# A change to a kernel

A Trainium2 kernel in raw Bass. Each change is traced through the code before it is run; then its result is given, and at the end why.

## The inputs

From the reference program:

~~~python
kernel_name = 'mk_xattn_ffn_d1_seqx_r8_d9a661'
~~~

The reference program's inputs, by name, type and shape:

~~~text
x: float32 [2, 512, 128]
ctx_1024: float32 [2, 32, 128]
L0_xattn_Wq: float32 [128, 128]
L0_xattn_Wk: float32 [128, 128]
L0_xattn_Wv: float32 [128, 128]
L0_xattn_Wo: float32 [128, 128]
L0_xattn_bo: float32 [128]
L0_ffn_centroids: float32 [8, 128]
L0_ffn_gamma: float32 [8, 128]
L0_ffn_beta: float32 [8, 128]
L0_ffn_W1: float32 [8, 512, 128]
L0_ffn_b1: float32 [8, 512]
L0_ffn_W2: float32 [8, 128, 512]
L0_ffn_b2: float32 [8, 128]
~~~

## The kernel

This version passes the check below. Parts that the changes do not touch are left out, as marked.

~~~python
from contextlib import ExitStack
import concourse.bass as bass
from concourse import mybir
F32 = mybir.dt.float32
BF16 = mybir.dt.bfloat16
I32 = mybir.dt.int32
ALU = mybir.AluOpType
ACT = mybir.ActivationFunctionType
X = mybir.AxisListType.X
P = 128
B, T, D = 2, 512, 128
TB = T // P
NT = B * TB
KV = 32
H, HD = 16, 8
HC = P // KV
C = H // HC
E, F = 8, 512
FC = F // P
EPS = 1e-5
SCALE = float(HD) ** -0.5
NEG = -1e37
NS = NT + E - 1
ROW = D + 3
LANES = 4
WARM = 5
VW = HC * HD + HC
YW = D + E
STOK = (0, 1, 5)
NOBODY = 4096
PA = dict(wk=0, ctx=128, wv=192, wq=320)
PA_W = 448
PB = dict(wo=0, wot=128, cen=256, gam=264, bet=272, b1=280, bo=312)
PB_W = 313
CF = dict(ident=0, gap=128, center=136, hmask=264, vmask=280, ones=312, desc=316, code=324, expert=332, slot=340, row=356)
CF_W = 357
CB = dict(ident=0, before=128, ones=256, spread=384, causal=896, lane=1024)
CB_W = 1152
def xattn_moe(nc, x, xt, pa, pb, cf, cb, b2, w1, w2, out):
    rows = nc.dram_tensor("token_rows", [B * T, ROW], F32, kind="Internal").ap()
# ... lines 41 to 44 left out
    with ctx:
        def sb(name, shape, dt=F32):
            return ctx.enter_context(nc.sbuf_tensor(name, shape, dt))
        def sem(name):
            return ctx.enter_context(nc.semaphore(name))
# ... lines 50 to 52 left out
        pbs = sb("pbs", [P, PB_W])
        cfs = sb("cfs", [P, CF_W])
        cbw = sb("cbw", [P, CB_W], mybir.dt.uint16)
        cbs = cbw[:, :].bitcast(BF16)
        b2s = sb("b2s", [1, E * D])
        w1s = sb("w1s", [P, E, F])
        w2s = sb("w2s", [P, E, FC * D])
        b2b = sb("b2b", [P, E, D])
        b1t = pbs[:, PB["b1"]:PB["b1"] + E * FC].rearrange("p (e c) -> p e c", e=E)
        ident = cfs[:, 0:P]
        identb = cbs[:, 0:P]
        identc = cfs[:, 0:YW]
# ... lines 65 to 77 left out
        xnt = sb("xnt", [P, NT * P])
# ... lines 79 to 82 left out
        rden = sb("rden", [P, B, TB * C, HC])
        o = sb("o", [P, B, T])
        ot = sb("ot", [P, B, T])
        st2 = sb("st2", [P, NT, 6])
        mv2 = sb("mv2", [P, NT, 2])
        u2 = sb("u2", [P, B, 2, TB])
        sd2 = sb("sd2", [P, B, 2, TB])
        r2 = sb("r2", [P, B, 2, TB])
# ... lines 91 to 94 left out
        oh = sb("oh", [P, NT + 1, E], BF16)
        pay = sb("pay", [P, NT, ROW])
        cnt = sb("cnt", [P, 2, E], I32)
        onesf = sb("onesf", [P, E])
        end = sb("end", [P, 2, E])
        mine = sb("mine", [P, NT, E])
        rank = sb("rank", [P, NT], I32)
        low = sb("low", [P, NT], I32)
        high = sb("high", [P, NT], I32)
        row_oh = sb("row_oh", [P, NT, P], BF16)
        base = sb("base", [P, NT, E])
        first_slot = sb("first_slot", [P, NT])
# ... lines 107 to 123 left out
        fin = sb("fin", [P, NS, D])
        ps = ctx.enter_context(nc.psum_tensor("ps", [P, 8, 512], F32))
        def sems(names):
            return [sem(n) for n in names.split()]
        s_x = [sem(f"s_x{b}") for b in range(B)]
        s_pa, s_pb, s_cf, s_cb, s_xt, s_b2, s_w1, s_w2 = sems("s_pa s_pb s_cf s_cb s_xt s_b2 s_w1 s_w2")
        s_blank, s_const, s_bcast, s_ctx4, s_kt, s_kblk, s_v4p, s_v4, s_vones = sems(
            "s_blank s_const s_bcast s_ctx4 s_kt s_kblk s_v4p s_v4 s_vones")
        s_cent, s_cents, s_woc, s_wocs, s_m, s_ms, s_xb = sems("s_cent s_cents s_woc s_wocs s_m s_ms s_xb")
        s_ve, s_sd, s_xn, s_xnt, s_xnts = sems("s_ve s_sd s_xn s_xnt s_xnts")
        s_stok, s_max, s_split, s_nmt, s_nmts = sems("s_stok s_max s_split s_nmt s_nmts")
        s_st, s_exp, s_pv, s_o, s_ot, s_ots, s_y = sems("s_st s_exp s_pv s_o s_ot s_ots s_y")
        s_oh, s_u2, s_sd2, s_nmr, s_paya, s_z, s_rank, s_row_oh, s_tile_oh, s_ids, s_idx, s_etab, s_written = sems(
            "s_oh s_u2 s_sd2 s_nmr s_paya s_z s_rank s_row_oh s_tile_oh s_ids s_idx s_etab s_written")
        s_zl = [sem(f"s_zl{j}") for j in range(LANES)]
        s_zt, s_zts, s_w1c, s_h, s_hs, s_hts, s_f, s_fb, s_fin, s_t2, s_out = sems(
            "s_zt s_zts s_w1c s_h s_hs s_hts s_f s_fb s_fin s_t2 s_out")
        s_dve = sem("s_dve")
        CREDIT = 2
        block = ctx.enter_context(nc.Block())
        @block.sync
        def _(sp):
            sp.dma_start(xs[:, 0:TB, :], x_tiles[0]).then_inc(s_x[0], 16)
            sp.dma_start(cfs[:, :], cf).then_inc(s_cf, 16)
            sp.dma_start(xs[:, TB:, :], x_tiles[1]).then_inc(s_x[1], 16)
            sp.dma_start(pbs[:, :], pb).then_inc(s_pb, 16)
            sp.dma_start(xts[:, :], xt).then_inc(s_xt, 16)
            sp.dma_start(cbw[:, :], cb).then_inc(s_cb, 16)
            sp.dma_start(b2s[:, :], b2).then_inc(s_b2, 16)
            sp.dma_start(w1s[:, :, :], w1).then_inc(s_w1, 16)
            sp.dma_start(w2s[:, :, :], w2).then_inc(s_w2, 16)
            for b in range(B):
                sp.wait_ge(s_paya, b + 1)
                sp.wait_ge(s_z, b + 1)
                sp.dma_start(row_tiles[b], pay[:, b * TB:(b + 1) * TB, :]).then_inc(s_written, 16)
        @block.gpsimd
        def _(pool):
            nc.gpsimd.memset(tiny[:, :], 1.0).then_inc(s_const, 1)
            nc.gpsimd.memset(oh[:, NT, :], 0.0)
            nc.gpsimd.memset(onesf[:, :], 1.0).then_inc(s_const, 1)
            pool.wait_ge(s_pa, 16)
            for b in range(B):
                c0 = PA["ctx"] + b * KV
                last = nc.gpsimd.tensor_copy(ctx4[:, b, :, :],
                                             pas[:, c0:c0 + KV].unsqueeze(1).to_broadcast([P, HC, KV]))
            last.then_inc(s_ctx4, 1)
            pool.wait_ge(s_cf, 16)
            nc.gpsimd.tensor_copy(v4[:, :, :, HC * HD:].rearrange("p b c h -> p (b c) h"),
                                  cfs[:, CF["ones"]:CF["ones"] + HC].unsqueeze(1).to_broadcast([P, B * C, HC])
                                  ).then_inc(s_vones, 1)
            nc.gpsimd.memset(zl[:, :, :], 0.0).then_inc(s_blank, 1)
            pool.wait_ge(s_b2, 16)
            nc.gpsimd.partition_broadcast(b2b[:, :, :].rearrange("p e d -> p (e d)"), b2s[0:1, :],
                                          channels=P).then_inc(s_bcast, 1)
            pool.wait_ge(s_blank, 1)
            pool.wait_ge(s_idx, 1)
            pool.wait_ge(s_written, 16 * B)
            def gather(n):
                if n >= LANES:
                    pool.wait_ge(s_zl[n % LANES], 16 * (n // LANES))
                    pool.wait_ge(s_zt, n - LANES + 1)
                    pool.wait_ge(s_t2, n - LANES + 1)
                nc.gpsimd.indirect_dma_start(
                    out=zl[:, n % LANES, :], out_offset=None,
                    in_=rows, in_offset=bass.IndirectOffsetOnAxis(ap=idx[:, n:n + 1], axis=0),
                    bounds_check=B * T - 1, oob_is_err=False).then_inc(s_zl[n % LANES], 16)
            def send(n):
                pool.wait_ge(s_fin, n + 1)
                nc.gpsimd.indirect_dma_start(
                    out=out_rows, out_offset=bass.IndirectOffsetOnAxis(ap=idx[:, n:n + 1], axis=0),
                    in_=fin[:, n, :], in_offset=None, bounds_check=B * T - 1, oob_is_err=False).then_inc(s_out, 16)
            for n in range(NS + 6):
                if n < NS:
                    gather(n)
                if n >= 6:
                    send(n - 6)
            pool.wait_ge(s_out, 16 * NS)
        @block.scalar
        def _(act):
            act.dma_start(pas[:, :], pa).then_inc(s_pa, 16)
            act.wait_ge(s_const, 1)
            nc.scalar.activation(tiny[:, 1:2], tiny[:, 0:1], ACT.Sqrt)
            def std(b):
                act.wait_ge(s_ve, b + 1)
                t = slice(b * TB, (b + 1) * TB)
                nc.scalar.activation(sd[:, t], ve[:, t], ACT.Sqrt).then_inc(s_sd, 1)
            std(0)
            act.wait_ge(s_cent, 1)
            nc.scalar.copy(cfs[:, CF["gap"]:CF["gap"] + E], ps[:, 0, 0:E]).then_inc(s_cents, 1)
            act.wait_ge(s_m, 1)
            nc.scalar.copy(ms[:, 0, :], ps[:, 6, :]).then_inc(s_ms, 1)
            act.wait_ge(s_xnt, 1)
            nc.scalar.copy(xnt[:, 0:T], ps[:, 2, :]).then_inc(s_xnts, 1)
            act.wait_ge(s_woc, 1)
            nc.scalar.copy(pbs[:, PB["cen"]:PB["cen"] + E], ps[:, 1, 0:E]).then_inc(s_wocs, 1)
            std(1)
            act.wait_ge(s_m, 2)
            nc.scalar.copy(ms[:, 1, :], ps[:, 7, :]).then_inc(s_ms, 1)
            act.wait_ge(s_xnt, 2)
            nc.scalar.copy(xnt[:, T:], ps[:, 3, :]).then_inc(s_xnts, 1)
            act.wait_ge(s_xt, 16)
            act.wait_ge(s_pb, 16)
            nc.scalar.activation(xts[:, :], xts[:, :], ACT.Identity, bias=pbs[:, PB["bo"]:PB["bo"] + 1]
                                 ).then_inc(s_xb, 1)
            nc.scalar.activation(tiny[:, 2:3], tiny[:, 0:1], ACT.Exp)
            for b in range(B):
                for c in range(C):
                    act.wait_ge(s_st, b * C + c + 1)
                    nc.scalar.activation(pt[:, b, c, :], ps[:, 2 + c % 2, :], ACT.Exp, scale=SCALE).then_inc(s_exp, 1)
            nc.scalar.activation(tiny[:, 1:2], tiny[:, 0:1], ACT.Sqrt)
            for b in range(B):
                act.wait_ge(s_ot, b + 1)
                nc.scalar.copy(ot[:, b, :], ps[:, b, :]).then_inc(s_ots, 1)
                act.wait_ge(s_u2, b + 1)
                nc.scalar.activation(sd2[:, b, :, :], u2[:, b, :, :], ACT.Sqrt).then_inc(s_sd2, 1)
                yb = 6 if b == 0 else 2
                act.wait_ge(s_nmr, b + 1)
                for k in range(TB):
                    last = nc.scalar.activation(pay[:, b * TB + k, 0:D],
                                                ps[:, yb + k // 2, (k % 2) * 256:(k % 2) * 256 + D], ACT.Identity,
                                                scale=r2[:, b, 1, k:k + 1], bias=nmr[:, b, k:k + 1])
                last.then_inc(s_z, 1)
            nc.scalar.activation(tiny[:, 3:4], tiny[:, 0:1], ACT.Sigmoid)
            act.wait_ge(s_etab, 1)
            act.wait_ge(s_w1, 16)
            def stage(n, par, lane, seen, e, later=True):
                if later:
                    act.wait_ge(s_h, n - 1)
                nc.scalar.copy(w1c[:, par, :], w1s[:, bass.ds(e, 1), :].rearrange("p a n -> p (a n)")
                               ).then_inc(s_w1c, 1)
                act.wait_ge(s_zl[lane], seen * 16 + 16)
                zrow = zl[:, lane, :]
                nc.scalar.activation(alpha[:, bass.ds(n, 1)], zrow[:, D + 2:D + 3], ACT.Sigmoid)
                nc.scalar.activation(t2[:, bass.ds(n, 1), :].rearrange("p a n -> p (a n)"), zrow[:, 0:D], ACT.Identity,
                                     scale=zrow[:, D:D + 1], bias=zrow[:, D + 1:D + 2]).then_inc(s_t2, 1)
            def relu(n, par):
                act.wait_ge(s_hs, n + 1 + CREDIT)
                act.wait_ge(s_f, n + 1)
                nc.scalar.activation(hts[:, par, :], hs[:, par, :], ACT.Relu).then_inc(s_hts, 1)
            regs = [act.alloc_register(name=f"act_end{k}") for k in range(3)]
            act.load(regs[0:2], etab[0:1, 0:2])
            act.load(regs[2:3], etab[0:1, NS - 1:NS])
            e_end = [act.snap(r, min_val=0, max_val=E - 1) for r in regs]
            for n in range(2):
                stage(n, n, n, 0, e_end[n], later=False)
            regs = [act.alloc_register(name=f"act_expert{k}") for k in range(4)]
            with act.Fori(0, 3) as i:
                act.load(regs, etab[0:1, bass.ds(i * 4 + 2, 4)])
                ee = [act.snap(r, min_val=0, max_val=E - 1) for r in regs]
                for j in range(4):
                    stage(i * 4 + 2 + j, j % 2, (2 + j) % LANES, i + (2 + j) // LANES, ee[j])
# ... lines 275 to 279 left out
        def _(dve):
            chain = [0]
            def ranks(b):
                return ps[:, 0 if b == 0 else 5, 0:TB * E].rearrange("p (t e) -> p t e", e=E)
            def link(ins):
                chain[0] += 1
                ins.then_inc(s_dve, 1)
                dve.wait_ge(s_dve, chain[0])
            def link_both(one, two):
                one.then_inc(s_dve, 1)
                two.then_inc(s_dve, 1)
                chain[0] += 2
                dve.wait_ge(s_dve, chain[0])
            def stats(b):
                dve.wait_ge(s_x[b], 16)
                for t in range(b * TB, (b + 1) * TB):
                    last = nc.vector.bn_stats(st[:, t, :], xs[:, t, :])
                link(last)
                for t in range(b * TB, (b + 1) * TB):
                    last = nc.vector.bn_aggr(mv[:, t, :], st[:, t, :])
                link(last)
                t = slice(b * TB, (b + 1) * TB)
                nc.vector.tensor_scalar(ve[:, t], mv[:, t, 1], EPS, None, ALU.add).then_inc(s_ve, 1)
            def normalise(b):
                dve.wait_ge(s_sd, b + 1)
                link(nc.vector.reciprocal(rs[:, b * TB:(b + 1) * TB], sd[:, b * TB:(b + 1) * TB]))
                for t in range(b * TB, (b + 1) * TB):
                    last = nc.vector.tensor_scalar(xn[:, t, :], xs[:, t, :], mv[:, t, 0:1], rs[:, t:t + 1],
                                                   ALU.subtract, ALU.mult)
                last.then_inc(s_xn, 1)
            def spread_keys(b):
                nc.vector.tensor_tensor(
                    kblk[:, b, :, :], ps[:, 4, b * KV:(b + 1) * KV].unsqueeze(1).to_broadcast([P, H, KV]),
                    cfs[:, CF["hmask"]:CF["hmask"] + H].unsqueeze(2).to_broadcast([P, H, KV]),
                    ALU.mult).then_inc(s_kblk, 1)
            stats(0)
            dve.wait_ge(s_cf, 16)
# ... lines 317 to 322 left out
            for b in range(B):
                nc.vector.tensor_tensor(
                    v4[:, b, :, 0:HC * HD], ps[:, 5, b * P:(b + 1) * P].rearrange("p (c n) -> p c n", c=C),
                    cfs[:, CF["vmask"]:CF["vmask"] + HC * HD].unsqueeze(1).to_broadcast([P, C, HC * HD]),
                    ALU.mult).then_inc(s_v4, 1)
            normalise(1)
            def head_max(b, k):
                n = b * TB + k
                dve.wait_ge(s_stok, n + 1)
                nc.vector.tensor_reduce(nm[:, b, k, :], ps[:, STOK[n % 3], :].rearrange("p (h k) -> p h k", h=H),
                                        X, ALU.max, negate=True).then_inc(s_max, 1)
            def split(b):
                dve.wait_ge(s_max, (b + 1) * TB)
                link(nc.vector.tensor_copy(nm2[:, b, :, 0, :], nm[:, b, :, :]))
                nc.vector.tensor_tensor(nm2[:, b, :, 1, :], nm[:, b, :, :], nm2[:, b, :, 0, :],
                                        ALU.subtract).then_inc(s_split, 1)
            def shift_rows(b):
                dve.wait_ge(s_nmt, b + 1)
                nc.vector.tensor_copy(nmt[:, b, :], ps[0:2 * H, 4, b * (T // 2):(b + 1) * (T // 2)].bitcast(BF16)
                                      ).then_inc(s_nmts, 1)
            for k in range(TB):
                head_max(0, k)
            split(0)
            head_max(1, 0)
            head_max(1, 1)
            shift_rows(0)
            head_max(1, 2)
            head_max(1, 3)
            split(1)
            shift_rows(1)
            for b in range(B):
                dve.wait_ge(s_pv, b + 1)
                pv = ps[:, 4:6, :].rearrange("p a (u n) -> p (a u) n", n=64)
                link(nc.vector.reciprocal(rden[:, b, :, :], pv[:, :, HC * HD:VW]))
                nc.vector.tensor_tensor(
                    o[:, b, :].rearrange("p (u h d) -> p u h d", h=HC, d=HD),
                    pv[:, :, 0:HC * HD].rearrange("p u (h d) -> p u h d", h=HC),
                    rden[:, b, :, :].unsqueeze(3).to_broadcast([P, TB * C, HC, HD]), ALU.mult).then_inc(s_o, 1)
                t = slice(b * TB, (b + 1) * TB)
                yb = 6 if b == 0 else 2
                ys = ps[:, yb:yb + 2, :].rearrange("p a (t n) -> p (a t) n", t=2)
                dve.wait_ge(s_y, b + 1)
                sc = ys[:, :, D:YW]
                descb = desc.unsqueeze(1).to_broadcast([P, TB, E])
                def stats2(k):
                    return nc.vector.bn_stats(st2[:, b * TB + k, :], ys[:, k, 0:D])
                link_both(nc.vector.tensor_reduce(mx[:, t], sc, X, ALU.max), stats2(0))
                link_both(nc.vector.tensor_tensor(top[:, 0, b, :, :], sc,
                                                  mx[:, t].unsqueeze(2).to_broadcast([P, TB, E]), ALU.is_equal),
                          stats2(1))
                link_both(nc.vector.tensor_tensor(top[:, 1, b, :, :], top[:, 0, b, :, :], descb, ALU.mult), stats2(2))
                link_both(nc.vector.tensor_reduce(mx2[:, t], top[:, 1, b, :, :], X, ALU.max), stats2(3))
                nc.vector.tensor_tensor(oh[:, t, :], descb, mx2[:, t].unsqueeze(2).to_broadcast([P, TB, E]),
                                        ALU.is_equal).then_inc(s_oh, 1)
                for k in range(TB):
                    last = nc.vector.bn_aggr(mv2[:, b * TB + k, :], st2[:, b * TB + k, :])
                link(last)
                nc.vector.tensor_scalar(u2[:, b, 0, :], mv2[:, t, 1], EPS, None, ALU.add)
                nc.vector.tensor_scalar(u2[:, b, 1, :], mv2[:, t, 1], 1.0 + EPS, EPS * EPS, ALU.mult,
                                        ALU.add).then_inc(s_u2, 1)
                def norm2():
                    dve.wait_ge(s_sd2, b + 1)
                    link(nc.vector.reciprocal(r2[:, b, :, :], sd2[:, b, :, :]))
                    nc.vector.scalar_tensor_tensor(nmr[:, b, :], mv2[:, t, 0], -1.0, r2[:, b, 1, :], ALU.mult,
                                                   ALU.mult).then_inc(s_nmr, 1)
                def payload():
                    nc.vector.scalar_tensor_tensor(pay[:, t, D], r2[:, b, 0, :], 1.0, sd2[:, b, 1, :], ALU.add,
                                                   ALU.mult)
                    nc.vector.tensor_copy(pay[:, t, D + 1], mv2[:, t, 0])
                    nc.vector.tensor_tensor(pay[:, t, D + 2], r2[:, b, 0, :], mx[:, t], ALU.mult).then_inc(s_paya, 1)
                def own_rank():
                    return nc.vector.tensor_tensor(mine[:, t, :], ranks(b), oh[:, t, :], ALU.mult)
                def whole_rank():
                    with nc.allow_low_precision("whole numbers below 2^11"):
                        return nc.vector.tensor_reduce(rank[:, t], mine[:, t, :], X, ALU.add)
                def row_of():
                    return nc.vector.tensor_scalar(low[:, t], rank[:, t], P - 1, None, ALU.bitwise_and)
                def row_onehot():
                    nc.vector.tensor_tensor(row_oh[:, t, :],
                                            cbs[:, CB["lane"]:CB["lane"] + P].unsqueeze(1).to_broadcast([P, TB, P]),
                                            low[:, t].unsqueeze(2).to_broadcast([P, TB, P]),
                                            ALU.is_equal).then_inc(s_row_oh, 1)
                if b == 0:
                    norm2()
                    payload()
                    dve.wait_ge(s_rank, 1)
                    link(own_rank())
                    link(whole_rank())
                    link(row_of())
                    row_onehot()
            dve.wait_ge(s_rank, 2)
            dve.wait_ge(s_const, 2)
            counts = ps[:, 5, TB * E:(TB + 1) * E]
            link_both(nc.vector.tensor_scalar(cnt[:, 0, :], counts, float(P - 1), None, ALU.add), own_rank())
            link_both(nc.vector.tensor_scalar(cnt[:, 1, :], cnt[:, 0, :], -P, None, ALU.bitwise_and), whole_rank())
            link_both(nc.vector.tensor_tensor_scan(end[:, 0, :], onesf[:, :], cnt[:, 1, :], 0.0, ALU.mult, ALU.add),
                      row_of())
            norm2()
            link_both(nc.vector.tensor_tensor(end[:, 1, :], end[:, 0, :], cnt[:, 1, :], ALU.subtract),
                      nc.vector.tensor_scalar(high[:, :], rank[:, :], -P, None, ALU.bitwise_and))
            row_onehot()
            link(nc.vector.tensor_tensor(base[:, :, :], oh[:, 0:NT, :],
                                         end[:, 1, :].unsqueeze(1).to_broadcast([P, NT, E]), ALU.mult))
            link(nc.vector.tensor_reduce(first_slot[:, :], base[:, :, :], X, ALU.add))
            link(nc.vector.tensor_tensor(tile[:, :], first_slot[:, :], high[:, :], ALU.add))
            link(nc.vector.tensor_tensor(tile_oh[:, :, :], tile[:, :].unsqueeze(2).to_broadcast([P, NT, NS]),
                                         cfs[:, CF["slot"]:CF["slot"] + NS].unsqueeze(1).to_broadcast([P, NT, NS]),
                                         ALU.is_equal))
            nc.vector.tensor_scalar(tile_code[:, 0, :, :], tile_oh[:, :, :], cfs[:, CF["row"]:CF["row"] + 1], None,
                                    ALU.mult)
            nc.vector.tensor_tensor(tile_code[:, 1, :, :], tile_oh[:, :, :],
                                    cfs[:, CF["code"]:CF["code"] + NT].unsqueeze(2).to_broadcast([P, NT, NS]),
                                    ALU.mult).then_inc(s_tile_oh, 1)
            payload()
            S1 = NS + 1
            link(nc.vector.tensor_tensor(ge[:, 0, :, :],
                                         cfs[:, CF["slot"]:CF["slot"] + S1].unsqueeze(2).to_broadcast([P, S1, E]),
                                         end[:, 0, :].unsqueeze(1).to_broadcast([P, S1, E]), ALU.is_ge))
            link(nc.vector.tensor_reduce(es[:, 0, :], ge[:, 0, :, :], X, ALU.add))
            link(nc.vector.tensor_scalar(es[:, 1, :], es[:, 0, :], float(E - 1), None, ALU.min))
            nc.vector.tensor_copy(etab[:, :], es[:, 1, :]).then_inc(s_etab, 1)
            dve.wait_ge(s_ids, 1)
            nc.vector.tensor_scalar(idx[:, :], ps[:, 4, 0:NS], float(NOBODY), None, ALU.add).then_inc(s_idx, 1)
            link(nc.vector.tensor_tensor(ge[:, 1, :, :], es[:, 1, :].unsqueeze(2).to_broadcast([P, S1, E]),
                                         cfs[:, CF["expert"]:CF["expert"] + E].unsqueeze(1).to_broadcast([P, S1, E]),
                                         ALU.is_equal))
            for k, name in ((2, "gam"), (3, "bet")):
                link(nc.vector.tensor_tensor(ge[:, k, :, :], ge[:, 1, :, :],
                                             pbs[:, PB[name]:PB[name] + E].unsqueeze(1).to_broadcast([P, S1, E]),
                                             ALU.mult))
                link(nc.vector.tensor_reduce((gsel if k == 2 else bsel)[:, :], ge[:, k, :, :], X, ALU.add))
            dve.wait_ge(s_bcast, 1)
            nc.vector.engine_nop().then_inc(s_zts, CREDIT)
            nc.vector.engine_nop().then_inc(s_hs, CREDIT)
            nc.vector.engine_nop().then_inc(s_fb, CREDIT)
            def scale_shift(n, par):
                dve.wait_ge(s_zt, n + 1)
                nc.vector.tensor_scalar(zts[:, par, :], ps[:, 6 + par, 0:P], gsel[:, bass.ds(n, 1)],
                                        bsel[:, bass.ds(n, 1)], ALU.mult, ALU.add).then_inc(s_zts, 1)
            def add_bias(n, par, e, later=True):
                dve.wait_ge(s_h, n + 1)
                if later:
                    dve.wait_ge(s_hts, n - 1)
                nc.vector.tensor_tensor(hs[:, par, :].rearrange("p (c n) -> p c n", c=FC),
                                        ps[:, par, :].rearrange("p (c n) -> p c n", c=FC),
                                        b1t[:, bass.ds(e, 1), :].rearrange("p a c -> p (a c)").unsqueeze(2)
                                        .to_broadcast([P, FC, P]), ALU.add).then_inc(s_hs, 1)
            def finish(n, par, e):
                dve.wait_ge(s_f, n + 1 + CREDIT)
                nc.vector.tensor_tensor(fb[:, par, :], ps[:, 4 + par, 0:D],
                                        b2b[:, bass.ds(e, 1), :].rearrange("p a n -> p (a n)"),
                                        ALU.add).then_inc(s_fb, 1)
                dve.wait_ge(s_t2, n + 1)
                dve.wait_ge(s_fb, n + 1 + CREDIT)
                nc.vector.scalar_tensor_tensor(fin[:, bass.ds(n, 1), :].rearrange("p a n -> p (a n)"), fb[:, par, :],
                                               alpha[:, bass.ds(n, 1)],
                                               t2[:, bass.ds(n, 1), :].rearrange("p a n -> p (a n)"),
                                               ALU.mult, ALU.add).then_inc(s_fin, 1)
            regs = [dve.alloc_register(name=f"dve_end{k}") for k in range(2 + NS - 12)]
            dve.load(regs[0:2], etab[0:1, 0:2])
# ... lines 483 to 501 left out
        def _(pe):
            mm = nc.tensor.matmul
            pe.wait_ge(s_pa, 16)
            mm(ps[:, 4, 0:B * KV], pas[:, 0:P], pas[:, PA["ctx"]:PA["ctx"] + B * KV],
               start=True, stop=True).then_inc(s_kt, 1)
            pe.wait_ge(s_cf, 16)
            pe.wait_ge(s_pb, 16)
            mm(ps[:, 0, 0:E], cfs[:, CF["center"]:CF["center"] + P], pbs[:, PB["cen"]:PB["cen"] + E],
               start=True, stop=True).then_inc(s_cent, 1)
            def fold_keys(b):
                pe.wait_ge(s_kblk, b + 1)
                mm(ps[:, 6 + b, :], pas[:, PA["wq"]:PA["wq"] + P], kblk[:, b, :, :].rearrange("p h k -> p (h k)"),
                   start=True, stop=True).then_inc(s_m, 1)
            def turn_x(b):
                pe.wait_ge(s_xn, b + 1)
                for k in range(TB):
                    last = nc.tensor.transpose(ps[:, 2 + b, k * P:(k + 1) * P], xn[:, b * TB + k, :], ident)
                last.then_inc(s_xnt, 1)
# ... lines 520 to 522 left out
            mm(ps[:, 1, 0:E], pbs[:, PB["wo"]:PB["wo"] + P], cfs[:, CF["gap"]:CF["gap"] + E],
               start=True, stop=True).then_inc(s_woc, 1)
            fold_keys(1)
            pe.wait_ge(s_ctx4, 1)
# ... lines 527 to 548 left out
            def shift_cols(b):
                pe.wait_ge(s_split, b + 1)
                for k in range(TB):
                    c0 = b * (T // 2) + k * 64
                    last = nc.tensor.transpose(ps[0:2 * H, 4, c0:c0 + 64].bitcast(BF16),
                                               nm2[:, b, k, :, :].rearrange("p a h -> p (a h)"), identb)
                last.then_inc(s_nmt, 1)
            def scores_t(b, c):
                n = b * C + c
                if n >= 2:
                    pe.wait_ge(s_exp, n - 1)
                pe.wait_ge(s_nmts, b + 1)
                bank = ps[:, 2 + c % 2, :]
                mm(bank, ms[:, b, c * P:(c + 1) * P], xnt[:, b * T:(b + 1) * T], start=True, stop=False)
                mm(bank[:, 0:KV], causal, identb[0:KV, 0:KV], start=False, stop=False)
                mm(bank, cbs[0:2 * H, CB["spread"] + c * P:CB["spread"] + (c + 1) * P], nmt[:, b, :],
                   start=False, stop=True).then_inc(s_st, 1)
            def weigh(b, c):
                pe.wait_ge(s_exp, b * C + c + 1)
                for k in range(TB):
                    u = k * C + c
                    last = mm(ps[:, 4 + u // 8, (u % 8) * 64:(u % 8) * 64 + VW], pt[:, b, c, k * P:(k + 1) * P],
                              v4[:, b, c, :], start=True, stop=True)
                if c == C - 1:
                    last.then_inc(s_pv, 1)
            def y_of(b, k):
                return ps[:, (6 if b == 0 else 2) + k // 2, (k % 2) * 256:(k % 2) * 256 + YW]
            def residual(b):
                for k in range(TB):
                    mm(y_of(b, k), xts[:, (b * TB + k) * P:(b * TB + k + 1) * P], identc, start=k % 2 == 0,
                       stop=False, skip_group_check=True)
            def turn_o(b):
                pe.wait_ge(s_o, b + 1)
                for k in range(TB):
                    last = nc.tensor.transpose(ps[:, b, k * P:(k + 1) * P], o[:, b, k * P:(k + 1) * P], ident)
                last.then_inc(s_ot, 1)
            def project(b):
                pe.wait_ge(s_ots, b + 1)
                for k in range(TB):
                    last = mm(y_of(b, k), ot[:, b, k * P:(k + 1) * P], wo_ext, start=False, stop=True,
                              skip_group_check=True)
                last.then_inc(s_y, 1)
            before = cbs[:, CB["before"]:CB["before"] + P]
            ones = cbs[:, CB["ones"]:CB["ones"] + P]
            def rank_batch_0():
                pe.wait_ge(s_oh, 1)
                out0 = ps[:, 0, 0:TB * E].rearrange("p (t e) -> p t e", e=E)
                last = mm(out0, before, oh[:, 0:TB, :], start=True, stop=False)
                for t in range(TB - 1):
                    last = mm(out0[:, t + 1:, :], ones, oh[:, t:t + 1, :].to_broadcast([P, TB - 1 - t, E]),
                              start=False, stop=t == TB - 2)
                last.then_inc(s_rank, 1)
            ranks1 = ps[:, 5, 0:(TB + 1) * E].rearrange("p (t e) -> p t e", e=E)
            def seed_ranks():
                pe.wait_ge(s_const, 2)
                for t in range(TB):
                    ins = mm(ranks1, ones, oh[:, t:t + 1, :].to_broadcast([P, TB + 1, E]), start=t == 0, stop=False)
                    if t == 0:
                        ins.then_inc(s_f, CREDIT)
# ... lines 608 to 623 left out
            pe.wait_ge(s_nmts, B)
            for c in range(C):
                scores_t(1, c)
                weigh(0, c)
            turn_o(0)
            weigh(1, 0)
            weigh(1, 1)
            project(0)
            weigh(1, 2)
            weigh(1, 3)
            residual(1)
            rank_batch_0()
            turn_o(1)
            seed_ranks()
            project(1)
            pe.wait_ge(s_oh, B)
            mm(ranks1, before, oh[:, TB:, :], start=False, stop=False)
            for t in range(TB, NT):
                last = mm(ranks1[:, t + 1 - TB:, :], ones, oh[:, t:t + 1, :].to_broadcast([P, NT - t, E]),
                          start=False, stop=t == NT - 1)
            last.then_inc(s_rank, 1)
            pe.wait_ge(s_row_oh, B)
            pe.wait_ge(s_tile_oh, 1)
            for t in range(NT):
                for part in range(2):
                    last = mm(ps[:, 4, 0:NS], row_oh[:, t, :], tile_code[:, part, t, :],
                              start=t + part == 0, stop=t == NT - 1 and part == 1)
            last.then_inc(s_ids, 1)
            for k in range(WARM):
                mm(ps[:, 1, :], cfs[:, 0:P], xnt[:, 0:T], start=True, stop=True)
            def turn(n, par, lane, seen):
                pe.wait_ge(s_zl[lane], seen * 16 + 16)
                pe.wait_ge(s_zts, n + 1)
                nc.tensor.transpose(ps[:, 6 + par, 0:P], zl[:, lane, 0:D], ident).then_inc(s_zt, 1)
            def first(n, par):
                pe.wait_ge(s_w1c, n + 1)
                pe.wait_ge(s_zts, n + 1 + CREDIT)
                pe.wait_ge(s_hs, n + 1)
                for c in range(FC):
                    last = mm(ps[:, par, c * P:(c + 1) * P], w1c[:, par, c * P:(c + 1) * P], zts[:, par, :],
                              start=True, stop=True)
                last.then_inc(s_h, 1)
            def second(n, par, e):
                pe.wait_ge(s_hts, n + 1)
                pe.wait_ge(s_fb, n + 1)
                for c in range(FC):
                    last = mm(ps[:, 4 + par, 0:D], hts[:, par, c * P:(c + 1) * P],
                              w2s[:, bass.ds(e, 1), c * D:(c + 1) * D].rearrange("p a n -> p (a n)"),
                              start=c == 0, stop=c == FC - 1)
                last.then_inc(s_f, 1)
            pe.wait_ge(s_etab, 1)
            pe.wait_ge(s_w2, 16)
            regs = [pe.alloc_register(name=f"pe_end{k}") for k in range(NS - 12)]
# ... lines 677 to 683 left out
            regs = [pe.alloc_register(name=f"pe_expert{k}") for k in range(4)]
            with pe.Fori(0, 3) as i:
                pe.load(regs, etab[0:1, bass.ds(i * 4, 4)])
                ee = [pe.snap(r, min_val=0, max_val=E - 1) for r in regs]
# ... lines 688 to 718 left out
def kernel(x, ctx_1024, L0_xattn_Wq, L0_xattn_Wk, L0_xattn_Wv, L0_xattn_Wo, L0_xattn_bo, L0_ffn_centroids,
# ... lines 720 to 724 left out
    def a(v):
        return np.asarray(v)
# ... lines 727 to 742 left out
    aps = [nc.dram_tensor(f"in_{k}", v.shape, mb.dt.from_np(v.dtype), kind="ExternalInput").ap()
           for k, v in arrays.items()]
    out = nc.dram_tensor("out", (B, T, D), mb.dt.float32, kind="ExternalOutput").ap()
# ... lines 746 to 749 left out
~~~

## The check

Each version is built for the chip and then run in the instruction-level simulator with its race detector on. The run must end, and the outputs must be finite and agree with the reference within bounds. A version can fail by a data race, a semaphore race, a deadlock, NaN or inf, wrong values, a read of memory that it has not written, or a refusal by the build. The simulator fills memory that was never written with NaN and refuses most reads of bytes that still belong to an earlier tile. The race detector takes semaphore waits and drains, with what follows from them, as order. Queue order serves between TensorE's matmuls and transposes, except in the row-tile case below; on another engine it does not order a compute instruction's write after an earlier compute instruction's read, whatever the distance. It also counts as data races, when nothing orders them, two engines on one PSUM bank and 32-partition quadrant, reads included; two matmuls from different row tiles of one tiling mode into one bank and quadrant; and two Pool instructions in which different Q7 cores both read or both write the same 16 partitions, the cores being counted from each operand's start partition. A wait on an engine's compute instruction covers its earlier compute instructions. Most reads of SBUF or PSUM bytes last written under another tensor's name are refused, padding included.

## Change 1, to the kernel above

~~~diff
--- before.py
+++ after.py
@@ -23,8 +23,9 @@
 NS = NT + E - 1
 ROW = D + 3
 LANES = 4
-WARM = 5
+WARM = 6, 8, 16
 VW = HC * HD + HC
+OT = (0, 1), (1, 6)
 YW = D + E
 STOK = (0, 1, 5)
 NOBODY = 4096
@@ -133,8 +134,8 @@
         s_ve, s_sd, s_xn, s_xnt, s_xnts = sems("s_ve s_sd s_xn s_xnt s_xnts")
         s_stok, s_max, s_split, s_nmt, s_nmts = sems("s_stok s_max s_split s_nmt s_nmts")
         s_st, s_exp, s_pv, s_o, s_ot, s_ots, s_y = sems("s_st s_exp s_pv s_o s_ot s_ots s_y")
-        s_oh, s_u2, s_sd2, s_nmr, s_paya, s_z, s_rank, s_row_oh, s_tile_oh, s_ids, s_idx, s_etab, s_written = sems(
-            "s_oh s_u2 s_sd2 s_nmr s_paya s_z s_rank s_row_oh s_tile_oh s_ids s_idx s_etab s_written")
+        s_oh, s_u2, s_sd2, s_nmr, s_paya, s_za, s_zd, s_rank, s_row_oh, s_tile_oh, s_ids, s_idx, s_etab, s_written = sems(
+            "s_oh s_u2 s_sd2 s_nmr s_paya s_za s_zd s_rank s_row_oh s_tile_oh s_ids s_idx s_etab s_written")
         s_zl = [sem(f"s_zl{j}") for j in range(LANES)]
         s_zt, s_zts, s_w1c, s_h, s_hs, s_hts, s_f, s_fb, s_fin, s_t2, s_out = sems(
             "s_zt s_zts s_w1c s_h s_hs s_hts s_f s_fb s_fin s_t2 s_out")
@@ -154,7 +155,8 @@
             sp.dma_start(w2s[:, :, :], w2).then_inc(s_w2, 16)
             for b in range(B):
                 sp.wait_ge(s_paya, b + 1)
-                sp.wait_ge(s_z, b + 1)
+                sp.wait_ge(s_za, b + 1)
+                sp.wait_ge(s_zd, b + 1)
                 sp.dma_start(row_tiles[b], pay[:, b * TB:(b + 1) * TB, :]).then_inc(s_written, 16)
         @block.gpsimd
         def _(pool):
@@ -232,17 +234,19 @@
                     nc.scalar.activation(pt[:, b, c, :], ps[:, 2 + c % 2, :], ACT.Exp, scale=SCALE).then_inc(s_exp, 1)
             nc.scalar.activation(tiny[:, 1:2], tiny[:, 0:1], ACT.Sqrt)
             for b in range(B):
-                act.wait_ge(s_ot, b + 1)
-                nc.scalar.copy(ot[:, b, :], ps[:, b, :]).then_inc(s_ots, 1)
+                for a in range(2):
+                    act.wait_ge(s_ot, b * 2 + a + 1)
+                    h = slice(a * T // 2, (a + 1) * T // 2)
+                    nc.scalar.copy(ot[:, b, h], ps[:, OT[b][a], 0:T // 2]).then_inc(s_ots, 1)
                 act.wait_ge(s_u2, b + 1)
                 nc.scalar.activation(sd2[:, b, :, :], u2[:, b, :, :], ACT.Sqrt).then_inc(s_sd2, 1)
                 yb = 6 if b == 0 else 2
                 act.wait_ge(s_nmr, b + 1)
-                for k in range(TB):
+                for k in range(2):
                     last = nc.scalar.activation(pay[:, b * TB + k, 0:D],
                                                 ps[:, yb + k // 2, (k % 2) * 256:(k % 2) * 256 + D], ACT.Identity,
                                                 scale=r2[:, b, 1, k:k + 1], bias=nmr[:, b, k:k + 1])
-                last.then_inc(s_z, 1)
+                last.then_inc(s_za, 1)
             nc.scalar.activation(tiny[:, 3:4], tiny[:, 0:1], ACT.Sigmoid)
             act.wait_ge(s_etab, 1)
             act.wait_ge(s_w1, 16)
@@ -350,14 +354,40 @@
             head_max(1, 3)
             split(1)
             shift_rows(1)
+            def tiles(b):
+                return slice(b * TB, (b + 1) * TB)
+            def own_rank(b):
+                dve.wait_ge(s_rank, b + 1)
+                return nc.vector.tensor_tensor(mine[:, tiles(b), :], ranks(b), oh[:, tiles(b), :], ALU.mult)
+            def whole_rank(b):
+                with nc.allow_low_precision("whole numbers below 2^11"):
+                    return nc.vector.tensor_reduce(rank[:, tiles(b)], mine[:, tiles(b), :], X, ALU.add)
+            def row_of(b):
+                return nc.vector.tensor_scalar(low[:, tiles(b)], rank[:, tiles(b)], P - 1, None, ALU.bitwise_and)
+            def row_onehot(b):
+                nc.vector.tensor_tensor(row_oh[:, tiles(b), :],
+                                        cbs[:, CB["lane"]:CB["lane"] + P].unsqueeze(1).to_broadcast([P, TB, P]),
+                                        low[:, tiles(b)].unsqueeze(2).to_broadcast([P, TB, P]),
+                                        ALU.is_equal).then_inc(s_row_oh, 1)
+            def normalise_o(b):
+                dve.wait_ge(s_pv, b + 1)
+                half = TB * C // 2
+                pv = [ps[:, 4 + a, :].rearrange("p (u n) -> p u n", n=64) for a in range(2)]
+                link_both(*[nc.vector.reciprocal(rden[:, b, a * half:(a + 1) * half, :], pv[a][:, :, HC * HD:VW])
+                            for a in range(2)])
+                for a in range(2):
+                    nc.vector.tensor_tensor(
+                        o[:, b, a * T // 2:(a + 1) * T // 2].rearrange("p (u h d) -> p u h d", h=HC, d=HD),
+                        pv[a][:, :, 0:HC * HD].rearrange("p u (h d) -> p u h d", h=HC),
+                        rden[:, b, a * half:(a + 1) * half, :].unsqueeze(3).to_broadcast([P, half, HC, HD]),
+                        ALU.mult).then_inc(s_o, 1)
             for b in range(B):
-                dve.wait_ge(s_pv, b + 1)
-                pv = ps[:, 4:6, :].rearrange("p a (u n) -> p (a u) n", n=64)
-                link(nc.vector.reciprocal(rden[:, b, :, :], pv[:, :, HC * HD:VW]))
-                nc.vector.tensor_tensor(
-                    o[:, b, :].rearrange("p (u h d) -> p u h d", h=HC, d=HD),
-                    pv[:, :, 0:HC * HD].rearrange("p u (h d) -> p u h d", h=HC),
-                    rden[:, b, :, :].unsqueeze(3).to_broadcast([P, TB * C, HC, HD]), ALU.mult).then_inc(s_o, 1)
+                normalise_o(b)
+                if b == 1:
+                    link(own_rank(0))
+                    link(whole_rank(0))
+                    link(row_of(0))
+                    row_onehot(0)
                 t = slice(b * TB, (b + 1) * TB)
                 yb = 6 if b == 0 else 2
                 ys = ps[:, yb:yb + 2, :].rearrange("p a (t n) -> p (a t) n", t=2)
@@ -386,41 +416,30 @@
                     nc.vector.scalar_tensor_tensor(nmr[:, b, :], mv2[:, t, 0], -1.0, r2[:, b, 1, :], ALU.mult,
                                                    ALU.mult).then_inc(s_nmr, 1)
                 def payload():
+                    for k in range(2, TB):
+                        last = nc.vector.tensor_scalar(pay[:, b * TB + k, 0:D], ys[:, k, 0:D],
+                                                       mv2[:, b * TB + k, 0:1], r2[:, b, 1, k:k + 1],
+                                                       ALU.subtract, ALU.mult)
+                    last.then_inc(s_zd, 1)
                     nc.vector.scalar_tensor_tensor(pay[:, t, D], r2[:, b, 0, :], 1.0, sd2[:, b, 1, :], ALU.add,
                                                    ALU.mult)
                     nc.vector.tensor_copy(pay[:, t, D + 1], mv2[:, t, 0])
                     nc.vector.tensor_tensor(pay[:, t, D + 2], r2[:, b, 0, :], mx[:, t], ALU.mult).then_inc(s_paya, 1)
-                def own_rank():
-                    return nc.vector.tensor_tensor(mine[:, t, :], ranks(b), oh[:, t, :], ALU.mult)
-                def whole_rank():
-                    with nc.allow_low_precision("whole numbers below 2^11"):
-                        return nc.vector.tensor_reduce(rank[:, t], mine[:, t, :], X, ALU.add)
-                def row_of():
-                    return nc.vector.tensor_scalar(low[:, t], rank[:, t], P - 1, None, ALU.bitwise_and)
-                def row_onehot():
-                    nc.vector.tensor_tensor(row_oh[:, t, :],
-                                            cbs[:, CB["lane"]:CB["lane"] + P].unsqueeze(1).to_broadcast([P, TB, P]),
-                                            low[:, t].unsqueeze(2).to_broadcast([P, TB, P]),
-                                            ALU.is_equal).then_inc(s_row_oh, 1)
                 if b == 0:
                     norm2()
                     payload()
-                    dve.wait_ge(s_rank, 1)
-                    link(own_rank())
-                    link(whole_rank())
-                    link(row_of())
-                    row_onehot()
             dve.wait_ge(s_rank, 2)
             dve.wait_ge(s_const, 2)
             counts = ps[:, 5, TB * E:(TB + 1) * E]
-            link_both(nc.vector.tensor_scalar(cnt[:, 0, :], counts, float(P - 1), None, ALU.add), own_rank())
-            link_both(nc.vector.tensor_scalar(cnt[:, 1, :], cnt[:, 0, :], -P, None, ALU.bitwise_and), whole_rank())
+            link_both(nc.vector.tensor_scalar(cnt[:, 0, :], counts, float(P - 1), None, ALU.add), own_rank(1))
+            link_both(nc.vector.tensor_scalar(cnt[:, 1, :], cnt[:, 0, :], -P, None, ALU.bitwise_and), whole_rank(1))
             link_both(nc.vector.tensor_tensor_scan(end[:, 0, :], onesf[:, :], cnt[:, 1, :], 0.0, ALU.mult, ALU.add),
-                      row_of())
+                      row_of(1))
             norm2()
+            payload()
             link_both(nc.vector.tensor_tensor(end[:, 1, :], end[:, 0, :], cnt[:, 1, :], ALU.subtract),
                       nc.vector.tensor_scalar(high[:, :], rank[:, :], -P, None, ALU.bitwise_and))
-            row_onehot()
+            row_onehot(1)
             link(nc.vector.tensor_tensor(base[:, :, :], oh[:, 0:NT, :],
                                          end[:, 1, :].unsqueeze(1).to_broadcast([P, NT, E]), ALU.mult))
             link(nc.vector.tensor_reduce(first_slot[:, :], base[:, :, :], X, ALU.add))
@@ -433,7 +452,6 @@
             nc.vector.tensor_tensor(tile_code[:, 1, :, :], tile_oh[:, :, :],
                                     cfs[:, CF["code"]:CF["code"] + NT].unsqueeze(2).to_broadcast([P, NT, NS]),
                                     ALU.mult).then_inc(s_tile_oh, 1)
-            payload()
             S1 = NS + 1
             link(nc.vector.tensor_tensor(ge[:, 0, :, :],
                                          cfs[:, CF["slot"]:CF["slot"] + S1].unsqueeze(2).to_broadcast([P, S1, E]),
@@ -578,16 +596,25 @@
                     mm(y_of(b, k), xts[:, (b * TB + k) * P:(b * TB + k + 1) * P], identc, start=k % 2 == 0,
                        stop=False, skip_group_check=True)
             def turn_o(b):
-                pe.wait_ge(s_o, b + 1)
+                if b == 1:
+                    pe.wait_ge(s_za, 1)
+                    pe.wait_ge(s_zd, 1)
                 for k in range(TB):
-                    last = nc.tensor.transpose(ps[:, b, k * P:(k + 1) * P], o[:, b, k * P:(k + 1) * P], ident)
-                last.then_inc(s_ot, 1)
+                    if k % 2 == 0:
+                        pe.wait_ge(s_o, b * 2 + k // 2 + 1)
+                    last = nc.tensor.transpose(ps[:, OT[b][k // 2], k % 2 * P:(k % 2 + 1) * P], o[:, b, k * P:(k + 1) * P], ident)
+                    if k % 2 == 1:
+                        last.then_inc(s_ot, 1)
             def project(b):
-                pe.wait_ge(s_ots, b + 1)
                 for k in range(TB):
+                    if k % 2 == 0:
+                        pe.wait_ge(s_ots, b * 2 + k // 2 + 1)
                     last = mm(y_of(b, k), ot[:, b, k * P:(k + 1) * P], wo_ext, start=False, stop=True,
                               skip_group_check=True)
                 last.then_inc(s_y, 1)
+            def keep_clock_up(bank, times):
+                for k in range(times):
+                    mm(ps[:, bank, :], cbs[:, 0:P], cbs[:, 0:512], start=True, stop=True)
             before = cbs[:, CB["before"]:CB["before"] + P]
             ones = cbs[:, CB["ones"]:CB["ones"] + P]
             def rank_batch_0():
@@ -633,6 +660,7 @@
             weigh(1, 3)
             residual(1)
             rank_batch_0()
+            keep_clock_up(1, WARM[0])
             turn_o(1)
             seed_ranks()
             project(1)
@@ -642,6 +670,7 @@
                 last = mm(ranks1[:, t + 1 - TB:, :], ones, oh[:, t:t + 1, :].to_broadcast([P, NT - t, E]),
                           start=False, stop=t == NT - 1)
             last.then_inc(s_rank, 1)
+            keep_clock_up(1, WARM[1])
             pe.wait_ge(s_row_oh, B)
             pe.wait_ge(s_tile_oh, 1)
             for t in range(NT):
@@ -649,8 +678,7 @@
                     last = mm(ps[:, 4, 0:NS], row_oh[:, t, :], tile_code[:, part, t, :],
                               start=t + part == 0, stop=t == NT - 1 and part == 1)
             last.then_inc(s_ids, 1)
-            for k in range(WARM):
-                mm(ps[:, 1, :], cfs[:, 0:P], xnt[:, 0:T], start=True, stop=True)
+            keep_clock_up(1, WARM[2])
             def turn(n, par, lane, seen):
                 pe.wait_ge(s_zl[lane], seen * 16 + 16)
                 pe.wait_ge(s_zts, n + 1)
~~~

### Trace

1. Hunks in order.
 - Constants: `WARM = 6, 8, 16`; new `OT = (0, 1), (1, 6)`.
 - Semaphores: `s_z` becomes `s_za`, `s_zd`.
 - Sync: the row store waits for both.
 - Scalar: the `ot` copy splits into halves of 256 columns from banks `OT[b][a]`; the `pay` loop covers k = 0, 1 only.
 - Vector: rank helpers take b; `normalise_o` splits the reciprocal and the multiply by bank 4 and 5; the batch 0 ranks move into the b = 1 trip; `payload` gains k = 2, 3 from PSUM and, for b = 1, moves before the slot work.
 - Tensor: `turn_o` and `project` wait by halves; `turn_o(1)` waits for `s_za`, `s_zd`; `keep_clock_up` writes bank 1 at three places.

2. Layout of the halves. `weigh` puts u = k*4 + c at bank `4 + u // 8`, so bank 4 holds k = 0, 1 and bank 5 holds k = 2, 3. `normalise_o` takes `half` = 16 // 2 = 8 units from each bank, width 64, which matches. Each multiply writes 8*4*8 = 256 columns of `o`, exactly k = 0, 1 or k = 2, 3. `link_both` waits for both reciprocals before either multiply reads `rden`.

3. Values of `s_o`: b = 0 gives 1, 2 and b = 1 gives 3, 4. `turn_o` waits `b * 2 + k // 2 + 1`: k = 0 wants 1 (or 3), k = 2 wants 2 (or 4). All increments come from Vector in its order. `weigh(1, 0)` overwrites banks 4 and 5 after `turn_o(0)`, which has waited for 2, so both multiplies of batch 0 have read them. `seed_ranks` overwrites bank 5 after `turn_o(1)` waited for 4. These removals of whole-batch waits lose nothing.

4. Transposes of batch 0. k = 0, 1 go to bank 0 columns 0:256, k = 2, 3 to bank 1 columns 0:256. Scalar waits `s_ot` 1 and reads bank 0 while TensorE may write bank 1: different banks. Did anyone still read banks 0 and 1 from `STOK`? `pe.wait_ge(s_nmts, B)` precedes, and `shift_rows(1)` follows every `head_max` on Vector. `ot` halves are disjoint, and `project(0)` waits `s_ots` 1, then 2.

5. Banks 0 and 1 after that. `rank_batch_0` writes bank 0 and `keep_clock_up(1, 6)` writes bank 1. Could the Scalar copy of batch 0's second half still be reading bank 1? `project(0)` stands before both on TensorE and waited for `s_ots` 2.

6. Bank 6 for batch 1's second half. It holds `y_of(0, 0)` and `y_of(0, 1)`. Scalar reads them for `pay` at k = 0, 1, then increments `s_za`. Vector reads bank 6 in the maxima, the equality test and `stats2(0..1)`, all before payload(0)'s `s_zd`. `turn_o(1)` waits `s_za` 1 and `s_zd` 1, and a wait on an engine's compute instruction covers its earlier compute instructions, so bank 6 is free. Scalar later reads bank 6 after `s_ot` 4; the next writer, `turn(0, ...)`, comes after `project(1)` waited `s_ots` 4.

7. Can those waits form a cycle? `s_za` 1 needs `s_nmr` 1, from `norm2` at b = 0, which needs `s_sd2` 1 and so `s_u2` 1, and behind that `s_y` 1. `project(0)` is earlier on TensorE than `turn_o(1)`. `s_zd` 1 comes in payload(0), before Vector reaches `normalise_o(1)`, which needs `s_pv` 2 from `weigh(1, 3)`, also earlier. `own_rank(0)` needs `s_rank` 1 from `rank_batch_0`, placed before `turn_o(1)` and wanting only `s_oh` 1. Scalar at b = 1 wants `s_ot` 3 and 4, which need `s_o` 3 and 4, and both were issued by Vector before `own_rank(0)`. The chain ends.

8. Batch 1 turns. k = 0, 1 write bank 1 after the warm matmuls in TensorE's queue; k = 2, 3 write bank 6 while Scalar may read bank 1. Vector reading bank 0 for `own_rank(0)` meets no TensorE write there: bank 0 is next written by `first(0, 0)`, which waits `s_hs` 1, given by an `engine_nop` far after `own_rank(0)`. The delay of the batch 0 ranks is therefore protected.

9. `payload` in PSUM. Do Scalar and Vector meet in one bank? Scalar's k = 0, 1 give `yb + 0`; Vector's k = 2, 3 give `ys` index 2, 3, which is `yb + 1`. For b = 0 these are 6 and 7, for b = 1 they are 2 and 3. Vector's earlier reads of bank `yb` end before `s_nmr`, which Scalar waits for. The new `tensor_scalar` has one PSUM input, SBUF output and two fp32 [P, 1] scalars, which is legal. Its result (y - mean) * r2 equals Scalar's r2*y + nmr with nmr = -mean*r2.

10. Vector read-after-write in `payload`. `r2` is linked in `norm2`; `mv2` by `link(last)`; `mx` by the first `link_both`; `sd2` by the `s_sd2` wait. At the second call the closures see b = 1, with `t`, `ys` and `yb` of that trip. The calls in order give `s_zd` 1, 2 and `s_paya` 1, 2. Scalar gives `s_za` 1, 2. The store waits b + 1 on all three, so all 131 columns have been written: Scalar and Vector tiles, and D, D+1, D+2.

11. Ranks. `own_rank(0)` reads `oh`, whose write precedes a linked `bn_aggr`; then `mine`, `rank` and `low` are each linked before use. `own_rank(1)` places a second `s_rank` 2 wait between two instructions, already met. `row_of(1)` is in a `link_both`, ahead of `high` and `row_onehot(1)`. `s_row_oh` reaches 2 as TensorE wants.

12. `seed_ranks` and the batch 1 rank matmuls form one open group in bank 5, with `project(1)` between them in banks 2 and 3. Any `start=True` of the new warm matmuls clears bits only in bank 1. `keep_clock_up(1, 8)` follows the closing rank matmul. Bank 1 was last read by Scalar for `ot`, covered by `s_ots` 3 and 4 in `project(1)`. The 16 at the end are before `first(1, 1)` on the same queue, and the `s_ids` group in bank 4 is closed.

13. Warm operands: `cbs[:, 0:P]` and `cbs[:, 0:512]` are bf16, inside 1152 columns, 512 fp32 results fit one bank. `cbs` was consumed earlier through `identb`, in transposes whose results `s_nmts` B reports, so it has been loaded. The loading wait itself is in lines left out. Old `WARM` as an integer and `s_z` have no remaining printed use; whether left-out lines name them does not show. One more semaphore is small against the 256 on the core, of which some are reserved.

14. Weighing. No printed line leaves an access unordered, a count short or a value changed. The riskiest new access is TensorE's transpose into bank 6 over batch 0's y; `pe.wait_ge(s_za, 1)` with `pe.wait_ge(s_zd, 1)` closes it. The forecast is that the version passes.

Verdict before the run: it passes the check (chance of passing: 91 in 100).

### Result

The version passed the check.

## Why change 1 passed

A near version failed with a data race:

~~~text
PsumBankConflict: PSUM bank conflict (core 0): Activation READ(ps) and the earlier DVE READ(ps) both use PSUM bank 7, partitions 0-31, and nothing orders them: the earlier instruction is DVE instruction #68 and engine Activation is only synchronized with DVE instructions through #67.
[cut]
~~~

From that version to this one:

~~~diff
--- before.py
+++ after.py
@@ -243,5 +243,5 @@
                 yb = 6 if b == 0 else 2
                 act.wait_ge(s_nmr, b + 1)
-                for k in range(TB - 1):
+                for k in range(2):
                     last = nc.scalar.activation(pay[:, b * TB + k, 0:D],
                                                 ps[:, yb + k // 2, (k % 2) * 256:(k % 2) * 256 + D], ACT.Identity,
@@ -417,7 +417,9 @@
                                                    ALU.mult).then_inc(s_nmr, 1)
                 def payload():
-                    nc.vector.tensor_scalar(pay[:, b * TB + TB - 1, 0:D], ys[:, TB - 1, 0:D],
-                                            mv2[:, b * TB + TB - 1, 0:1], r2[:, b, 1, TB - 1:TB],
-                                            ALU.subtract, ALU.mult).then_inc(s_zd, 1)
+                    for k in range(2, TB):
+                        last = nc.vector.tensor_scalar(pay[:, b * TB + k, 0:D], ys[:, k, 0:D],
+                                                       mv2[:, b * TB + k, 0:1], r2[:, b, 1, k:k + 1],
+                                                       ALU.subtract, ALU.mult)
+                    last.then_inc(s_zd, 1)
                     nc.vector.scalar_tensor_tensor(pay[:, t, D], r2[:, b, 0, :], 1.0, sd2[:, b, 1, :], ALU.add,
                                                    ALU.mult)
~~~

The easiest place to break is the shared evacuation of the y tiles, where Scalar and Vector both read PSUM in the same period. `ys` packs two tiles per bank, so k = 0, 1 lie in bank `yb` and k = 2, 3 in `yb + 1`: banks 6 and 7 for b = 0, and 2 and 3 for b = 1.

The passing code cuts exactly there. Scalar runs `for k in range(2)` and Vector runs `for k in range(2, TB)`. Both start after `nmr` is signalled, and nothing orders them after that. `act.wait_ge(s_nmr, b + 1)` covers Vector's earlier reads only.

The near version's Scalar loop was `range(TB - 1)`, so its k = 2 read bank 7 while Vector's `tensor_scalar` read tile `TB - 1`, also in bank 7. The message names bank 7, an Activation read and a DVE read, with Activation synchronized only through #67. DVE #68 is likely that `tensor_scalar`, and #67 likely the `nmr` write.

The deciding rule is in the stated check and the message: two engines on one PSUM bank and quadrant conflict, reads included. The Trainium skill's PSUM page says the same of the chip and measured ScalarE reads against VectorE reads colliding. The passing version on a chip: not run.

The trace in hindsight. The forecast was right. Step 9 decided it: it placed Scalar's k = 0, 1 in bank `yb` and Vector's k = 2, 3 in `yb + 1`, and noted that earlier Vector reads end before `s_nmr`. The near version's message confirms that this bank split is the deciding fact, although step 14 ranked the bank 6 reuse as riskier. Steps 6 and 7 close that reuse and the possible cycle.



Step 13 rested on left-out lines for the load wait of `cbs` and for other uses of `WARM` and `s_z`; the pass settles those for the check.

To carry over. When a loop that reads PSUM tiles is divided between Scalar and Vector, map each tile index to its bank and check that the cut falls on a bank boundary, or that a wait orders the two engines; disjoint columns and read-only access do not help.
